# A change to a kernel

A Trainium2 kernel in raw Bass. Each change is traced through the code before it is run; then its result is given, and at the end why.

## The inputs

From the reference program:

~~~python
kernel_name = 'mk_prb_d1_jaxref_r8_18a394'
~~~

The reference program's inputs, by name, type and shape:

~~~text
L0_attn_x: float32 [8, 512, 128]
L0_attn_c_attn_w: float32 [384, 128]
L0_attn_c_attn_b: float32 [384]
L0_attn_q2l_w: float32 [32, 8]
L0_attn_q2l_b: float32 [32]
L0_attn_kv2l_w: float32 [32, 8]
L0_attn_kv2l_b: float32 [32]
L0_attn_l2o_w: float32 [8, 32]
L0_attn_l2o_b: float32 [8]
L0_attn_wqk_w: float32 [32, 32]
L0_attn_wqk_b: float32 [32]
L0_attn_cproj_w: float32 [128, 128]
L0_attn_cproj_b: float32 [128]
L0_ffn_router_w: float32 [7, 128]
L0_ffn_routing_bias: float32 [7]
L0_ffn_sw1: float32 [352, 128]
L0_ffn_sw2: float32 [128, 352]
L0_ffn_sw3: float32 [352, 128]
L0_ffn_ew1: float32 [7, 352, 128]
L0_ffn_ew2: float32 [7, 128, 352]
L0_ffn_ew3: float32 [7, 352, 128]
~~~

## The kernel

This version passes the check below. Parts that the changes do not touch are left out, as marked.

~~~python
import numpy as np
import concourse.bass as bass
from concourse import mybir
from contextlib import ExitStack
F32 = mybir.dt.float32
F32R = mybir.dt.float32r
BF16 = mybir.dt.bfloat16
I32 = mybir.dt.int32
U32 = mybir.dt.uint32
ALU = mybir.AluOpType
ACT = mybir.ActivationFunctionType
AX = mybir.AxisListType
B, T, C = 8, 512, 128
H = 16
HD = C // H
L = 32
I = 352
E = 7
P = 128
N = B * T
NT = N // P
HG = P // L
G_PER_PAIR = H // HG
PAIRS = B // 2
PT = 2 * T
QT = T // P
STEPS = PAIRS * H
GROUPS = STEPS // HG
SLOTS = 6
KROWS = 3 * L
# ... lines 31 to 39 stand in the diff
TT = TC // P
CHUNKS = N // TC
CW = C + 4
YRING = 4
ETILES = NT + E - 1
# ... lines 45 to 50 stand in the diff
    cos = np.repeat(np.cos(ang), 2, axis=1).T
    sin = np.repeat(np.sin(ang), 2, axis=1).T
    sign = np.where(np.arange(L) % 2 == 0, -1.0, 1.0)[:, None]
    mask = np.zeros((P, T), np.float32)
    mask[:, T - P:] = np.where(np.arange(P)[None, :] <= np.arange(P)[:, None], 0.0, MASKED)
    sumsel = np.zeros((P, 2 * YW), np.float32)
    for q in range(4):
        for d in range(YW):
            sumsel[L * q + d, (q // 2) * YW + d] = 1.0
# ... lines 60 to 64 left out
    return {
        "pad": pad,
        "meta": meta,
        "ident": np.eye(P, dtype=np.float32),
# ... lines 69 to 71 left out
        "sumsel": sumsel,
# ... lines 73 to 78 left out
def build(nc, d, out):
    ctx = ExitStack()
    with ctx:
        def keep(name, shape, dt):
            return ctx.enter_context(nc.sbuf_tensor(name, shape, dt))
        def sem(name):
            return ctx.enter_context(nc.semaphore(name))
        bank = [ctx.enter_context(nc.psum_tensor(f"bank{i}", [P, 512], F32)) for i in range(8)]
        xn_rows = nc.dram_tensor("xn_rows", [N, C], F32, kind="Internal").ap()
        sorted_x = nc.dram_tensor("sorted_x", [ETABLE * P, CW], F32, kind="Internal").ap()
        ident = keep("ident_sb", [P, P], F32)
# ... lines 90 to 99 left out
        with attn_stack:
            def sb(name, shape, dt):
                return attn_stack.enter_context(nc.sbuf_tensor(name, shape, dt))
# ... lines 103 to 114 left out
            sumsel = sb("sumsel_sb", [P, 2 * YW], F32)
# ... lines 116 to 124 left out
            prologue(nc, d, bank, sem, ident, xnT, wf, biases, wqk, wqk_b, wvT, wout, const_row, cosr, sinr, mask,
                     sumsel, consts, meta, xn_rows, sorted_x)
            attention(nc, d, bank, sem, sb, shared_in, w13s, w2s, xres, mixed_out, consts, ident, xnT, pos, w_shared,
                      meta, tile_expert, xH, xL, wf, biases, wqk, wqk_b, wvT, wout, const_row, cosr, sinr, mask,
                      sumsel, xn_rows, sorted_x, out)
        experts(nc, d, bank, sem, shared_in, w13s, w2s, mixed_out, ident, xnT, w_shared, tile_expert, sorted_x,
                out)
def prologue(nc, d, bank, sem, ident, xnT, wf, biases, wqk, wqk_b, wvT, wout, const_row, cosr, sinr, mask, sumsel,
# ... lines 133 to 135 left out
    with tmp:
        def sb(name, shape, dt):
            return tmp.enter_context(nc.sbuf_tensor(name, shape, dt))
# ... lines 139 to 175 left out
        with nc.Block() as block:
# ... lines 177 to 228 left out
            def _(pe):
                def transposes(i):
                    for t in range(XB * i, XB * (i + 1)):
# ... lines 232 to 234 left out
                        nc.tensor.transpose(bank[t // 4 % 2][:, P * (t % 4):P * (t % 4 + 1)], x[:, t, :],
                                            ident[:]).then_inc(xt_ready, 1)
                def logits(i):
                    for t in range(XB * i, XB * (i + 1)):
                        if t % 4 == 0:
                            pe.wait_ge(xt_copied, t // 4 + 1)
                        last = nc.tensor.matmul(LG[:, E * t:E * (t + 1)], xnT[:, P * t:P * (t + 1)], routerT[:],
                                                start=True, stop=True, skip_group_check=True)
                    last.then_inc(logits_ready, 1)
# ... lines 244 to 248 left out
                for k in range(4):
                    for g in range(G_PER_PAIR):
                        first, n = k // 2, 2 if k == 2 else 1
                        at = k * G_PER_PAIR + g
                        step = 2 * G_PER_PAIR
                        dst = bank[2][:, at:at + 1] if n == 1 else bank[2][:, at:at + step + 1:step]
                        last = nc.tensor.matmul(dst, spread[:, k, P * g:P * (g + 1)], bqkv[:, first:first + n],
                                                start=True, stop=True, skip_group_check=True)
                last.then_inc(bias_ready, 1)
# ... lines 258 to 266 left out
            def _(dve):
                def norm_stats(i):
                    dve.wait_ge(x_in[i], 16)
                    for t in range(XB * i, XB * (i + 1)):
                        last = nc.vector.bn_stats(stats[:, t, :], x[:, t, :])
                    last.then_inc(stats_ready, 1)
                    dve.wait_ge(stats_ready, i + 1)
                    for t in range(XB * i, XB * (i + 1)):
                        last = nc.vector.bn_aggr(mv[:, t, :], stats[:, t, :])
                    last.then_inc(mean_ready, 1)
# ... lines 277 to 279 left out
                def normalise(i):
                    dve.wait_ge(sd_ready, i + 1)
                    nc.vector.reciprocal(rstd[:, XB * i:XB * (i + 1)], sd[:, XB * i:XB * (i + 1)]
                                         ).then_inc(rstd_ready, 1)
                    dve.wait_ge(rstd_ready, i + 1)
                    for t in range(XB * i, XB * (i + 1)):
                        nc.vector.tensor_scalar(x[:, t, :], x[:, t, :], mv[:, t, 0:1], rstd[:, t:t + 1],
                                                ALU.subtract, ALU.mult).then_inc(xn_ready, 1)
                def fold_rest(k):
                    dve.wait_ge(fold_high, k + 1)
                    nc.vector.tensor_tensor(wf[:, k, 1, :], bank[4 + k][:], wf[:, k, 0, :].bitcast(F32),
                                            ALU.subtract).then_inc(fold_low, 1)
# ... lines 292 to 305 left out
def attention(nc, d, bank, sem, sb, shared_in, w13s, w2s, xres, mixed_out, consts, ident, xnT, pos, w_shared,
              meta, tile_expert, xH, xL, wf, biases, wqk, wqk_b, wvT, wout, const_row, cosr, sinr, mask, sumsel,
              xn_rows, sorted_x, out):
    Kst = sb("Kst", [P, SLOTS, PT], F32R)
    Qst = sb("Qst", [P, SLOTS, PT], F32R)
# ... lines 311 to 313 left out
    dQL = sb("dQL", [P, 2, PT], F32R)
    tk1 = sb("tk1", [P, PT], F32)
# ... lines 316 to 330 stand in the diff
    GC = G_PER_PAIR * C
    kvT = yn_flat[:, 0:GC].rearrange("p (g c) -> p g c", c=C)
# ... lines 333 to 343 left out
    before = sb("before", [P, E], F32)
# ... lines 345 to 350 left out
    posf = sb("posf", [P, NT], F32)
    small = sb("small", [P, NT], F32)
# ... lines 353 to 358 stand in the diff
    prefix_ready, routed, pos_ready = sem("prefix_ready"), sem("routed"), sem("pos_ready")
    meta_set = sem("meta_set")
    set_up = sem("set_up")
    y_clear = sem("y_clear")
    xh_ready, xl_ready = sem("xh_ready"), sem("xl_ready")
    pa_ready, pb_ready, pa_used, pb_used = sem("pa_ready"), sem("pb_ready"), sem("pa_used"), sem("pb_used")
    k_roped, q_roped, kh_ready, kl_ready, qh_ready = (sem("k_roped"), sem("q_roped"), sem("kh_ready"),
# ... lines 366 to 375 stand in the diff
    xres_in, xres_const = sem("xres_in"), sem("xres_const")
    row_in = [sem(f"row_in{i}") for i in range(4)]
    row_sorted = [sem(f"row_sorted{i}") for i in range(4)]
    FIRST, LAST = -2 * HG - 1, STEPS + 1
# ... lines 380 to 387 left out
    def split_pair(n):
        return (n + 9) // H if (n + 9) % H == 0 and (n + 9) // H < PAIRS else None
    def out_part(n):
        pair, part = n // H - 1, n % H - 1
        return (pair, part) if 0 <= pair < PAIRS - 1 and 0 <= part < 4 else (None, None)
# ... lines 393 to 396 left out
    with nc.Block() as block:
        @block.sync
        def _(sp):
# ... lines 400 to 404 left out
            for n in range(FIRST, LAST):
                r = n + 2
                if 0 <= r < NT:
                    if r >= 4:
                        sp.wait_ge(row_sorted[r % 4], 16 * (r // 4))
# ... lines 410 to 422 stand in the diff
                    if h == 0:
                        sp.wait_ge(kh_ready, 2 * G + 2)
                        sp.wait_ge(kl_ready, 2 * G + 2)
# ... lines 426 to 432 stand in the diff
                    for r, (kd, qd) in enumerate(((dKH, dQH), (dKL, dQH), (dKH, dQL))):
                        sp.dma_start(Kst[L * r:L * r + L, slot, :].bitcast(F32),
                                     kd[rows, G % 2, :].bitcast(F32)).then_inc(filled[slot], 16)
                        sp.dma_start(Qst[L * r:L * r + L, slot, :].bitcast(F32),
                                     qd[rows, G % 2, :].bitcast(F32)).then_inc(filled[slot], 16)
                if n % H == 7 and 0 <= n < STEPS:
                    pair = n // H
                    if pair:
                        sp.wait_ge(mixed_out, 16 * pair)
                    sp.dma_start(xres[:], d["x"][PT * pair:PT * (pair + 1), :].rearrange("(t p) c -> p t c", p=P)
                                 ).then_inc(xres_in, 16)
                pair, part = out_part(n)
                if part == 3:
                    sp.wait_ge(o_added, 2 * pair + 2)
                    sp.dma_start(out[PT * pair:PT * (pair + 1), :].rearrange("(t p) c -> p t c", p=P),
                                 xres[:]).then_inc(mixed_out, 16)
            for half in range(2):
                sp.wait_ge(o_added, 2 * (PAIRS - 1) + half + 1)
                rows = slice(PT * (PAIRS - 1) + T * half, PT * (PAIRS - 1) + T * (half + 1))
                sp.dma_start(out[rows, :].rearrange("(t p) c -> p t c", p=P),
                             xres[:, QT * half:QT * (half + 1), :]).then_inc(mixed_out, 16)
            for i in range(4):
                sp.wait_ge(row_sorted[i], 16 * (NT // 4))
        @block.gpsimd
        def _(pool):
# ... lines 458 to 470 stand in the diff
                    pool.wait_ge(pb_used, PB_USES * G + 4)
                    nc.gpsimd.tensor_tensor(tq1[:, T:PT], tq1[:, T:PT], tq2[:, T:PT], ALU.add).then_inc(q_roped, 1)
                if n % H == 11 and 0 <= n < STEPS:
                    pair = n // H
                    pool.wait_ge(xres_in, 16 * (pair + 1))
                    pool.wait_ge(wout_copied, 1)
                    nc.gpsimd.tensor_tensor(xres[:], xres[:], const_row[:].unsqueeze(1).to_broadcast([P, 2 * QT, C]),
                                            ALU.add).then_inc(xres_const, 1)
# ... lines 479 to 486 stand in the diff
                    pair = split_pair(n)
                    if pair is not None and j == 1:
                        pool.wait_ge(xh_ready, pair + 1)
                        nc.gpsimd.tensor_tensor(xL[:], xnT[:, PT * pair:PT * (pair + 1)], xH[:].bitcast(F32),
                                                ALU.subtract).then_inc(xl_ready, 1)
# ... lines 492 to 502 left out
                    if part == 3 and j >= 2:
# ... lines 504 to 509 left out
                        nc.gpsimd.tensor_tensor(dQL[:, G % 2, half], tq2[:, half], dQH[:, G % 2, half].bitcast(F32),
                                                ALU.subtract).then_inc(ql_ready, 1)
                    if part == 2 and j >= 2:
                        half = slice(T * (j - 2), T * (j - 1))
                        pool.wait_ge(kh_ready, 2 * G + j - 1)
                        nc.gpsimd.tensor_tensor(dKL[:, G % 2, half], tk1[:, half], dKH[:, G % 2, half].bitcast(F32),
                                                ALU.subtract).then_inc(kl_ready, 1)
                if 0 <= n < NT:
                    if n == 0:
                        pool.wait_ge(pos_ready, 1)
                        pool.wait_ge(set_up, 2)
# ... lines 521 to 528 left out
        def _(act):
            for n in range(FIRST, LAST):
                if n == ROUTE:
                    act.wait_ge(l_clipped, 1)
                    nc.scalar.activation(pr[:], lg[:], ACT.Exp, scale=-1.0).then_inc(neg_exp, 1)
                G, part = chunk(n)
                for i in range(8):
# ... lines 536 to 554 stand in the diff
                        nc.scalar.copy(ysb[:], Y[:]).then_inc(y_copied, 1)
                    pair, opart = out_part(n)
                    if opart in (0, 2) and i == 6:
                        act.wait_ge(ynT_ready, 2 * pair + opart // 2 + 1)
                        if 2 * pair + opart // 2:
                            act.wait_ge(out_ready, 2 * pair + opart // 2)
                        nc.scalar.copy(yT[:], M[:]).then_inc(ynT_copied, 1)
                    pair = split_pair(n)
                    if pair is not None and i == 2:
                        if pair:
                            act.wait_ge(pa_ready, pa_base(G_PER_PAIR * pair - 1) + 4)
                            act.wait_ge(pb_ready, PB_USES * (G_PER_PAIR * pair - 1) + 4)
                            act.wait_ge(xl_ready, pair)
                        nc.scalar.copy(xH[:], xnT[:, PT * pair:PT * (pair + 1)]).then_inc(xh_ready, 1)
                    if i in (1, 3) and part == 2:
                        f = i // 2
                        act.wait_ge(k_roped, 2 * G + f + 1)
                        if G >= 2 and f == 0:
                            for h in range(HG):
                                m = HG * (G - 2) + h
                                act.wait_ge(filled[m % SLOTS], 96 * (m // SLOTS + 1))
                        nc.scalar.copy(dKH[:, G % 2, T * f:T * (f + 1)], tk1[:, T * f:T * (f + 1)]
# ... lines 577 to 589 left out
                    if part == 3 and i == 7 and G % 2 == 0:
# ... lines 591 to 593 left out
                        nc.scalar.copy(v[:, G // 2 % 2, :, :, 0:HD].rearrange("p t h d -> p (t h) d"),
                                       PA[:].rearrange("p (t d) -> p t d", d=HD)).then_inc(pa_used, 1)
            for half in range(2):
                act.wait_ge(ynT_ready, 2 * (PAIRS - 1) + half + 1)
                if half == 0:
                    act.wait_ge(out_ready, 2 * (PAIRS - 1))
# ... lines 600 to 608 stand in the diff
                    pe.wait_ge(pos_ready, 1)
            def pv(m, js):
                head = m % (2 * HG)
                vs = v[:, m // (2 * HG) % 2].rearrange("p t h c -> p t (h c)")
                at = YW * head - (VW if m % 2 else 0)
                if js[0] == 0:
                    pe.wait_ge(pa_used, v_use(m // HG))
                    if m % 2 == 0:
                        if m:
                            pe.wait_ge(y_copied, m // 2)
                        else:
                            pe.wait_ge(y_clear, 1)
                            pe.wait_ge(set_up, 3)
# ... lines 622 to 631 stand in the diff
                    last.then_inc(pv_done, 1)
            def project(G, part, piece):
                g = G % G_PER_PAIR
# ... lines 635 to 648 left out
            for t in range(NT // 2, NT):
                last = nc.tensor.matmul(LG[:, E * t:E * (t + 1)], xnT[:, P * t:P * (t + 1)], routerT[:],
                                        start=True, stop=True, skip_group_check=True)
            last.then_inc(logits_ready, 1)
            for n in range(FIRST, LAST):
                G, part = chunk(n)
# ... lines 655 to 666 stand in the diff
                                             Kst[0:SROWS, n % SLOTS, T * b + P * j:T * b + P * (j + 1)],
# ... lines 668 to 676 stand in the diff
                            if k >= 2:
                                pe.wait_ge(s_max, k - 1)
                            nc.tensor.matmul(S[b][:, 0:w],
# ... lines 680 to 694 stand in the diff
                            last = nc.tensor.transpose(M[:, P * t:P * (t + 1)], yn[:, pair % 2, 2 * opart + t, :],
                                                       ident[:])
                        last.then_inc(ynT_ready, 1)
                        issued["yt"] += 1
                    if opart in (1, 3) and slot == 2:
                        m_free()
                        for t in range(QT):
                            last = nc.tensor.matmul(M[:, C * t:C * (t + 1)], yT[:, P * t:P * (t + 1)], wout[:],
                                                    start=True, stop=True, skip_group_check=True)
                        last.then_inc(out_ready, 1)
# ... lines 705 to 710 stand in the diff
                        if f == 0:
                            pe.wait_ge(pa_used, pa_base(G) + 4)
                        else:
# ... lines 714 to 716 left out
                    if part == 3 and slot >= 2 and G % 2 == 0:
                        pe.wait_ge(pa_used, pa_base(G) + 5)
                        for t in range(QT * (slot - 2), QT * (slot - 1)):
                            tok = PT * (G // G_PER_PAIR) + P * t
                            g = G % G_PER_PAIR
                            last = nc.tensor.matmul(PA[:, 2 * HG * HD * t:2 * HG * HD * (t + 1)],
                                                    xnT[:, tok:tok + P],
                                                    wvT[:, HG * HD * g:HG * HD * (g + 2)], start=True, stop=True,
                                                    skip_group_check=True)
                        if slot == 3:
                            last.then_inc(pa_ready, 1)
                if n == FIRST:
                    pe.wait_ge(out_in, 16 * 5)
                    for g in range(G_PER_PAIR):
                        last = nc.tensor.matmul(M[:, 0:C], oproj[:, g, :], kvT[:, g, :], start=(g == 0),
                                                stop=(g == G_PER_PAIR - 1), skip_group_check=True)
                    last.then_inc(m1_ready, 1)
                if n == FIRST + 1:
                    pe.wait_ge(m1_copied, 1)
                    for g in range(G_PER_PAIR):
                        at = 4 * G_PER_PAIR + g
                        last = nc.tensor.matmul(M[:, C:C + 1], oproj[:, g, :], biases[:, at:at + 1],
                                                start=(g == 0), stop=(g == G_PER_PAIR - 1), skip_group_check=True)
                    last.then_inc(o_ready, 1)
                if n == FIRST + 2:
                    pe.wait_ge(o_spread, 2)
                    nc.tensor.matmul(M[:, 2 * C:3 * C], m1T, cprojT, start=True, stop=True, skip_group_check=True)
                    nc.tensor.matmul(M[:, 3 * C:4 * C], o_rep, cprojT, start=True, stop=True,
                                     skip_group_check=True).then_inc(wout_ready, 1)
                if n == ROUTE + 1:
                    pe.wait_ge(onehot_ready, 1)
                    pe.wait_ge(wout_copied, 1)
                    nc.tensor.matmul(M[:, 0:E * NT], tri[:], oh[:].rearrange("p e t -> p (e t)"),
# ... lines 750 to 765 stand in the diff
            pe.wait_ge(s_max, 8 * STEPS)
            for half in range(2):
                for t in range(QT):
                    last = nc.tensor.transpose((PA, PB)[half][:, P * t:P * (t + 1)],
                                               yn[:, (PAIRS - 1) % 2, QT * half + t, :], ident[:])
                last.then_inc(ynT_ready, 1)
            for half in range(2):
                pe.wait_ge(ynT_copied, 2 * (PAIRS - 1) + half + 1)
                for t in range(QT):
                    last = nc.tensor.matmul(S[half][:, C * t:C * (t + 1)], (yT, tk1)[half][:, P * t:P * (t + 1)],
                                            wout[:], start=True, stop=True, skip_group_check=True)
                last.then_inc(out_ready, 1)
        @block.vector
        def _(dve):
# ... lines 780 to 785 left out
            def choose_expert():
                dve.wait_ge(logits_ready, 3)
                chain(nc.vector.tensor_tensor(lg[:], LG[:, 0:E * NT].rearrange("p (t e) -> p e t", e=E),
                                              router_b[:].unsqueeze(2).to_broadcast([P, E, NT]), ALU.add))
# ... lines 790 to 792 left out
                chain(nc.vector.reciprocal(pr[:], pr[:]))
                chain(nc.vector.tensor_reduce(pm[:], pr[:].rearrange("p e t -> p t e"), AX.X, ALU.max))
                chain(nc.vector.tensor_tensor(oh[:], pr[:], pm[:].unsqueeze(1).to_broadcast([P, E, NT]),
                                              ALU.is_equal))
                chain(nc.vector.tensor_tensor(oh[:], oh[:], rank[:].unsqueeze(2).to_broadcast([P, E, NT]), ALU.mult))
                chain(nc.vector.tensor_reduce(ms[:], oh[:].rearrange("p e t -> p t e"), AX.X, ALU.max))
                nc.vector.tensor_tensor(oh[:], oh[:], ms[:].unsqueeze(1).to_broadcast([P, E, NT]),
# ... lines 800 to 824 left out
            def token_slots():
# ... lines 826 to 833 left out
                chain(nc.vector.tensor_tensor(cum[:], cum[:], oh[:], ALU.mult))
# ... lines 835 to 837 left out
            def rope(G, part, piece):
# ... lines 839 to 852 left out
                if ab == 0:
                    dve.wait_ge(pa_ready, pa_base(G) + 2 * part + f + 1)
                    nc.vector.scalar_tensor_tensor(t1[:, xs], PA[:], bias, cosr[:], ALU.add, ALU.mult
                                                   ).then_inc(pa_used, 1)
                else:
                    dve.wait_ge(pb_ready, PB_USES * G + 2 * part + f + 1)
                    nc.vector.scalar_tensor_tensor(t2[:, xs], PB[:], bias, sinr[:], ALU.add, ALU.mult
                                                   ).then_inc(pb_used, 1)
            for n in range(FIRST, LAST):
# ... lines 862 to 868 left out
                    token_slots()
                G, part = chunk(n)
# ... lines 871 to 881 stand in the diff
                                                       ).then_inc(s_max, 1)
                    pair, opart = out_part(n)
                    if opart in (1, 3) and i == 5:
                        dve.wait_ge(out_ready, 2 * pair + opart // 2 + 1)
                        dve.wait_ge(xres_const, pair + 1)
                        half = xres[:, 2 * (opart - 1):2 * (opart - 1) + QT, :].rearrange("p t c -> p (t c)")
# ... lines 888 to 904 stand in the diff
                if n == FIRST + 1:
                    dve.wait_ge(o_ready, 1)
                    nc.vector.tensor_tensor(o_col, M[:, C:C + 1], out_b, ALU.add).then_inc(o_spread, 1)
                    dve.wait_ge(o_spread, 1)
                    nc.vector.tensor_scalar(o_rep, ones[:], o_col, None, ALU.mult).then_inc(o_spread, 1)
                if n == FIRST + 2:
# ... lines 911 to 928 stand in the diff
                rows = xres[:, QT * half:QT * (half + 1), :].rearrange("p t c -> p (t c)")
                nc.vector.tensor_tensor(rows, rows, S[half][:], ALU.add).then_inc(o_added, 1)
def experts(nc, d, bank, sem, shared_in, w13s, w2s, mixed_out, ident, xnT, w_shared, tile_expert, sorted_x,
            out):
    tmp = ExitStack()
    with tmp:
        def sb(name, shape, dt):
            return tmp.enter_context(nc.sbuf_tensor(name, shape, dt))
# ... lines 937 to 961 left out
        gT_ready, gT_copied, y_ready, y_copied = (sem("gT_ready"), sem("gT_copied"), sem("ye_ready"),
# ... lines 963 to 968 left out
        XT, Y, GT, SY = bank[4], bank[5], bank[6:8], bank[6:8]
# ... lines 970 to 972 left out
        with nc.Block() as block:
# ... lines 974 to 989 left out
            def _(pool):
# ... lines 991 to 996 left out
                for t in range(ETILES):
                    pool.wait_ge(y_copied, t + 1)
# ... lines 999 to 1056 left out
            def _(pe):
# ... lines 1058 to 1061 left out
                def shared_hidden(c):
                    pe.wait_ge(xc_low, c + 1)
                    for k in range(3):
# ... lines 1065 to 1067 left out
                        for half in range(2):
                            cols = slice(half * I + P * k, half * I + P * k + IC[k])
                            last = split_product(bank[2 * (u % 2) + half][0:IC[k], :], w13sH[:, cols],
                                                 w13sL[:, cols], xcH[:, c % 2, :], xcL[:, c % 2, :])
                        last.then_inc(sh_ready, 1)
                def shared_out(c):
# ... lines 1074 to 1076 left out
                    for t in range(TT):
                        for k in range(3):
                            last = nc.tensor.matmul(SY[c % 2][:, C * t:C * (t + 1)],
                                                    hT[0:IC[k], c % 2, k, P * t:P * (t + 1)],
                                                    w2s[0:IC[k], k, :], start=(k == 0), stop=(k == 2),
                                                    skip_group_check=True)
# ... lines 1083 to 1100 left out
                for t in range(ETILES + 2):
                    if t < ETILES:
# ... lines 1103 to 1109 left out
                        for half in range(2):
                            cols = slice(I * half, I * (half + 1))
                            last = split_product(bank[2 * (t % 2) + half][:, 0:I], xsH[:, t % 2, :], xsL[:, t % 2, :],
# ... lines 1113 to 1116 left out
                    if 1 <= t <= ETILES:
# ... lines 1118 to 1123 left out
                        for k in range(3):
                            last = nc.tensor.transpose(GT[u % 2][0:IC[k], P * k:P * (k + 1)],
                                                       gg[:, u % 2, P * k:P * k + IC[k]], ident[:])
                        last.then_inc(gT_ready, 1)
                    if t >= 2:
# ... lines 1129 to 1132 left out
                        for k in range(3):
                            last = nc.tensor.matmul(Y[:, P * (u % 2):P * (u % 2 + 1)], gT[0:IC[k], u % 2, k, :],
# ... lines 1135 to 1138 left out
            def _(dve):
# ... lines 1140 to 1170 left out
                def shared_add(c):
                    dve.wait_ge(so_ready, c + 1)
                    for t in range(TT * c, TT * (c + 1)):
                        last = nc.vector.scalar_tensor_tensor(
# ... lines 1175 to 1255 left out
~~~

## The check

Each version is built for the chip and then run in the instruction-level simulator with its race detector on. The run must end, and the outputs must be finite and agree with the reference within bounds. A version can fail by a data race, a semaphore race, a deadlock, NaN or inf, wrong values, a read of memory that it has not written, or a refusal by the build. The simulator fills memory that was never written with NaN and refuses most reads of bytes that still belong to an earlier tile.

## Change 1, to the kernel above

~~~diff
--- before.py
+++ after.py
@@ -31,9 +31,8 @@
 SROWS = KROWS + 2
 VW = HD + 1
 YW = 2 * VW
-PW = [T, T, T // 2, P]
-POFF = [0, T, 2 * T, 2 * T + T // 2]
-PCOLS = sum(PW)
+PW = [T - P * j for j in range(QT)]
+PCOLS = T + P
 IC = [P, P, I - 2 * P]
 PB_USES = 5
 TC = 512
@@ -45,6 +44,10 @@
 ETABLE = ETILES + 2
 MASKED = -3.0e38
 SCALE = float(L) ** -0.5
+def key_tile(b, slot):
+    return slot if b == 0 else QT - 1 - slot
+def prob_at(b, j):
+    return (j if b == 0 else QT - 1 - j), (0 if 2 * PW[j] < PCOLS else PCOLS - PW[j])
 def shape_constants():
     inv = (1.0 / np.float32(10000.0) ** (np.arange(0, L, 2, dtype=np.float32) / np.float32(L))).astype(np.float32)
     ang = np.outer(np.arange(T, dtype=np.float32), inv).astype(np.float32)
@@ -316,15 +319,14 @@
     tq1 = sb("tq1", [P, PT], F32)
     tk2 = sb("tk2", [P, PT], F32)
     tq2 = sb("tq2", [P, PT], F32)
-    prob = sb("prob", [P, 2, 2, PCOLS], F32)
+    prob = sb("prob", [P, 2, QT, PCOLS], F32)
     v = sb("v", [P, 2, 2 * QT, 2 * HG, YW], F32)
     ysb = sb("ysb", [P, T], F32)
     yn = sb("yn", [P, 2, 2 * QT, C], F32)
     yT = sb("yT", [C, QT * P], F32)
     scratch = sb("scratch", [P, 2, T], BF16)
     mx = sb("mx", [P, 2, 2 * QT], F32)
-    nm = sb("nm", [P, 2, 4 * QT], F32R)
-    nmT = sb("nmT", [4 * QT, 2, P], F32R)
+    mxT = sb("mxT", [2 * QT, 2, 2, P], F32R)
     rz = sb("rz", [P, 2 * QT, 2], F32)
     xrow = sb("xrow", [P, 4, CW], F32)
     yn_flat = yn[:].rearrange("p a t c -> p (a t c)")
@@ -353,6 +355,7 @@
     S = bank[0:2]
     ST = bank[2:4]
     Y, PA, PB, M = bank[4], bank[5], bank[6], bank[7]
+    MXT = M[0:2 * QT, 0:P]
     l_clipped, neg_exp, onehot_ready = sem("l_clipped"), sem("neg_exp"), sem("onehot_ready")
     out_in, m1_ready, m1_copied, o_ready = sem("out_in"), sem("m1_ready"), sem("m1_copied"), sem("o_ready")
     o_spread, wout_ready, wout_copied = sem("o_spread"), sem("wout_ready"), sem("wout_copied")
@@ -366,10 +369,9 @@
                                                       sem("kl_ready"), sem("qh_ready"))
     ql_ready = sem("ql_ready")
     filled = [sem(f"filled{i}") for i in range(SLOTS)]
-    neg_in = [sem(f"neg_in{i}") for i in range(2)]
+    mx_in = [sem(f"mx_in{i}") for i in range(2)]
     s_ready, s_max = sem("s_ready"), sem("s_max")
-    neg_high, neg_ready, negT_ready, negT_copied = (sem("neg_high"), sem("neg_ready"), sem("negT_ready"),
-                                                    sem("negT_copied"))
+    mxT_ready, mxT_high, mxT_copied = sem("mxT_ready"), sem("mxT_high"), sem("mxT_copied")
     st_ready, exp_done, cut_done, pv_done = sem("st_ready"), sem("exp_done"), sem("cut_done"), sem("pv_done")
     y_copied, z_ready, rz_ready, z_used = sem("y_copied"), sem("z_ready"), sem("rz_ready"), sem("z_used")
     ynT_ready, ynT_copied, out_ready, o_added = sem("ynT_ready"), sem("ynT_copied"), sem("out_ready"), sem("o_added")
@@ -410,13 +412,14 @@
                     sp.dma_start(xrow[:, r % 4, 0:C], xn_rows[P * r:P * (r + 1), :]).then_inc(row_in[r % 4], 16)
                 m = n + 1
                 if 0 <= m < STEPS:
-                    sp.wait_ge(negT_copied, m + 1)
+                    sp.wait_ge(mxT_copied, m + 1)
                     if m < 2:
-                        sp.wait_ge(set_up, 5)
+                        sp.wait_ge(set_up, 3)
                     if m >= SLOTS:
                         sp.wait_ge(st_ready, 8 * (m - SLOTS) + 8)
-                    sp.dma_start(Qst[KROWS:SROWS, m % SLOTS, :].bitcast(F32), nmT[:, m % 2, :].bitcast(F32)
-                                 ).then_inc(neg_in[m % 2], 16)
+                    for hl in range(2):
+                        sp.dma_start(Qst[KROWS + hl:KROWS + hl + 1, m % SLOTS, :].bitcast(F32),
+                                     mxT[:, m % 2, hl, :].bitcast(F32)).then_inc(mx_in[m % 2], 16)
                 m = n + HG
                 if 0 <= m < STEPS:
                     G, h, slot = m // HG, m % HG, m % SLOTS
@@ -426,7 +429,7 @@
                         sp.wait_ge(qh_ready, 2 * G + 2)
                         sp.wait_ge(ql_ready, 2 * G + 2)
                     if m == 0:
-                        sp.wait_ge(set_up, 5)
+                        sp.wait_ge(set_up, 3)
                     if m >= SLOTS:
                         sp.wait_ge(st_ready, 8 * (m - SLOTS) + 8)
                     rows = slice(L * h, L * h + L)
@@ -458,13 +461,11 @@
             for n in range(FIRST, LAST):
                 if n == FIRST + 1:
                     pool.wait_ge(xl_ready, 1)
-                    nc.gpsimd.memset(Kst[KROWS:P, :, :].bitcast(F32), 1.0).then_inc(set_up, 1)
+                    nc.gpsimd.memset(Kst[KROWS:P, :, :].bitcast(F32), -1.0).then_inc(set_up, 1)
                     pool.wait_ge(set_up, 1)
                     nc.gpsimd.memset(xrow[:, :, C + 2:CW], 0.0)
                     nc.gpsimd.memset(v[:, :, :, :, HD:VW], 1.0).then_inc(set_up, 1)
                     nc.gpsimd.memset(v[:, :, :, :, VW:YW], 0.0).then_inc(set_up, 1)
-                    for par in range(2):
-                        nc.gpsimd.memset(prob[:, par, :, POFF[1]:POFF[1] + P], 0.0).then_inc(set_up, 1)
                 G, part = chunk(n)
                 if part == 3:
                     pool.wait_ge(pa_used, pa_base(G) + 4)
@@ -479,8 +480,8 @@
                 for j in range(QT):
                     if 0 <= n < STEPS:
                         pool.wait_ge(exp_done, 8 * n + 2 * j + 2)
-                        at = POFF[j] + (P if j == 1 else 0)
-                        diag = prob[:, n % 2, :, at:at + P]
+                        step = min(PW[j], PCOLS - PW[j])
+                        diag = prob[:, n % 2, j, 0:2 * step].rearrange("p (b k) -> p b k", b=2)[:, :, 0:P]
                         nc.gpsimd.affine_select(out=diag, in_=diag, compare_op=ALU.is_ge, fill=0.0, base=0,
                                                 pattern=[[0, 2], [1, P]], channel_multiplier=-1
                                                 ).then_inc(cut_done, 1)
@@ -536,19 +537,20 @@
                     if 0 <= n < STEPS:
                         if i == 0 and n >= 2:
                             act.wait_ge(pv_done, n - 1)
-                        j, b = i // 2, i % 2
+                        b = i % 2
+                        j = key_tile(b, i // 2)
                         act.wait_ge(st_ready, 8 * n + i + 1)
                         lo, q0 = P * j, min(P * j, T - 2 * P)
-                        at = POFF[j] + (P if j == 1 else 0)
-                        nc.scalar.activation(prob[:, n % 2, b, at:at + T - lo], ST[i % 2][:, lo - q0:T - q0],
+                        cell, at = prob_at(b, j)
+                        nc.scalar.activation(prob[:, n % 2, cell, at:at + PW[j]], ST[i % 2][:, lo - q0:T - q0],
                                              ACT.Exp, scale=SCALE).then_inc(exp_done, 1)
                     m = n + 1
-                    if i == 3 and 0 <= m < STEPS:
-                        act.wait_ge(negT_ready, m + 1)
+                    if i == 1 and 0 <= m < STEPS:
+                        act.wait_ge(mxT_ready, m + 1)
                         if m >= 2:
-                            act.wait_ge(neg_in[m % 2], 16 * (m // 2))
-                        nc.scalar.copy(nmT[:, m % 2, :], M[0:4 * QT, 0:P]).then_inc(negT_copied, 1)
-                    if i == 5 and 0 <= n - 1 < STEPS and n % 2 == 0:
+                            act.wait_ge(mx_in[m % 2], 32 * (m // 2))
+                        nc.scalar.copy(mxT[:, m % 2, 0, :], MXT).then_inc(mxT_high, 1)
+                    if i == 4 and 0 <= n - 1 < STEPS and n % 2 == 0:
                         act.wait_ge(pv_done, n)
                         if n >= 4:
                             act.wait_ge(z_ready, n // 2 - 1)
@@ -600,9 +602,9 @@
                 nc.scalar.copy((yT, tk1)[half][:, 0:T], (PA, PB)[half][:]).then_inc(ynT_copied, 1)
         @block.tensor
         def _(pe):
-            issued = {"neg": 0, "z": 0, "yt": 0, "o": 0}
+            issued = {"mx": 0, "z": 0, "yt": 0, "o": 0}
             def m_free():
-                for key, s in (("neg", negT_copied), ("z", z_used), ("yt", ynT_copied), ("o", o_added)):
+                for key, s in (("mx", mxT_copied), ("z", z_used), ("yt", ynT_copied), ("o", o_added)):
                     if issued[key]:
                         pe.wait_ge(s, issued[key])
                 if not issued["z"]:
@@ -622,10 +624,11 @@
                 pe.wait_ge(cut_done, 4 * m + js[-1] + 1)
                 for j in js:
                     for b in range(2):
-                        q = 2 * b + j % 2
+                        q = 2 * b + (j in (1, 2))
                         c0 = T - PW[j]
+                        cell, at_p = prob_at(b, j)
                         last = nc.tensor.matmul(Y[L * q:L * q + YW, c0:T], vs[:, QT * b + j, at:at + YW],
-                                                prob[:, m % 2, b, POFF[j]:POFF[j] + PW[j]],
+                                                prob[:, m % 2, cell, at_p:at_p + PW[j]],
                                                 start=(j < 2 and m % 2 == 0), stop=(j >= 2 and m % 2 == 1),
                                                 skip_group_check=True)
                 if js[-1] == QT - 1:
@@ -655,12 +658,12 @@
                 pair, opart = out_part(n)
                 for slot in range(QT):
                     if 0 <= n < STEPS:
-                        j = slot
-                        q0 = min(P * j, T - 2 * P)
                         for b in range(2):
-                            k = 8 * n + 2 * j + b
+                            j = key_tile(b, slot)
+                            q0 = min(P * j, T - 2 * P)
+                            k = 8 * n + 2 * slot + b
                             if slot == 0 and b == 0:
-                                pe.wait_ge(neg_in[n % 2], 16 * (n // 2 + 1))
+                                pe.wait_ge(mx_in[n % 2], 32 * (n // 2 + 1))
                             if k >= 2:
                                 pe.wait_ge(exp_done, k - 1)
                             nc.tensor.matmul(ST[b][:, 0:T - q0],
@@ -668,9 +671,10 @@
                                              Qst[0:SROWS, n % SLOTS, T * b + q0:T * (b + 1)],
                                              start=True, stop=True).then_inc(st_ready, 1)
                     if 0 <= n + 2 < STEPS:
-                        m, q = n + 2, QT - 1 - slot
-                        w = max(P * (q + 1), 2 * P)
+                        m = n + 2
                         for b in range(2):
+                            q = QT - 1 - key_tile(b, slot)
+                            w = max(P * (q + 1), 2 * P)
                             k = 8 * m + 2 * slot + b
                             if slot == 0 and b == 0:
                                 pe.wait_ge(filled[m % SLOTS], 96 * (m // SLOTS + 1))
@@ -680,15 +684,14 @@
                                              Qst[0:KROWS, m % SLOTS, T * b + P * q:T * b + P * (q + 1)],
                                              Kst[0:KROWS, m % SLOTS, T * b:T * b + w],
                                              start=True, stop=True).then_inc(s_ready, 1)
-                    if slot == 1 and 0 <= n + 1 < STEPS:
+                    if slot == 0 and 0 <= n + 1 < STEPS:
                         m = n + 1
-                        pe.wait_ge(neg_ready, m + 1)
+                        pe.wait_ge(s_max, 8 * m + 8)
                         m_free()
-                        nc.tensor.transpose(M[0:4 * QT, 0:P], nm[:, m % 2, :].bitcast(F32), ident[:]
-                                            ).then_inc(negT_ready, 1)
-                        issued["neg"] += 1
-                    if slot in (1, 2) and 0 <= n - 1 < STEPS:
-                        pv(n - 1, ((0, 1), (2, 3))[slot - 1])
+                        nc.tensor.transpose(MXT, mx[:, m % 2, :], ident[:]).then_inc(mxT_ready, 1)
+                        issued["mx"] += 1
+                    if slot == 1 and 0 <= n - 1 < STEPS:
+                        pv(n - 1, (0, 1, 2, 3))
                     if opart in (0, 2) and slot == 2:
                         m_free()
                         for t in range(QT):
@@ -705,6 +708,16 @@
                         issued["o"] += 1
                     if (part, slot) in PIECES:
                         project(G, *PIECES[part, slot])
+                    if slot == 2 and 0 <= n - 1 < STEPS and n % 2 == 0:
+                        pe.wait_ge(y_copied, n // 2)
+                        m_free()
+                        Z = M[:, 0:2 * YW * QT].rearrange("p (b q c) -> p q b c", b=2, q=QT)
+                        for q in range(QT):
+                            last = nc.tensor.matmul(Z[:, q], ysb[:, P * q:P * (q + 1)],
+                                                    sumsel[:].rearrange("p (b c) -> p b c", b=2), start=True, stop=True,
+                                                    skip_group_check=True)
+                        last.then_inc(z_ready, 1)
+                        issued["z"] += 1
                     if part == 3 and slot in (0, 1):
                         f = slot
                         pe.wait_ge(q_roped, 2 * G + f + 1)
@@ -750,16 +763,6 @@
                                      start=True, stop=True, skip_group_check=True)
                     nc.tensor.matmul(M[:, 2 * P:2 * P + E * NT], ones[:], oh[:].rearrange("p e t -> p (e t)"),
                                      start=True, stop=True, skip_group_check=True).then_inc(prefix_ready, 1)
-                if 0 <= n - 1 < STEPS and n % 2 == 0:
-                    pe.wait_ge(y_copied, n // 2)
-                    m_free()
-                    Z = M[:, 0:2 * YW * QT].rearrange("p (b q c) -> p q b c", b=2, q=QT)
-                    for q in range(QT):
-                        last = nc.tensor.matmul(Z[:, q], ysb[:, P * q:P * (q + 1)],
-                                                sumsel[:].rearrange("p (b c) -> p b c", b=2), start=True, stop=True,
-                                                skip_group_check=True)
-                    last.then_inc(z_ready, 1)
-                    issued["z"] += 1
             pe.wait_ge(z_used, STEPS // 2)
             pe.wait_ge(pa_used, pa_base(GROUPS))
             pe.wait_ge(pb_used, PB_USES * GROUPS)
@@ -871,11 +874,14 @@
                 for i in range(8):
                     if 0 <= n + 2 < STEPS:
                         m = n + 2
-                        b, q = i % 2, QT - 1 - i // 2
+                        b = i % 2
+                        q = QT - 1 - key_tile(b, i // 2)
                         w = P * (q + 1)
                         dve.wait_ge(s_ready, 8 * m + i + 1)
                         if 8 * m + i >= 2:
                             dve.wait_ge(s_max, 8 * m + i - 1)
+                        if i == 0 and m >= 2:
+                            dve.wait_ge(mxT_ready, m - 1)
                         nc.vector.tensor_tensor_reduce(scratch[:, i % 2, 0:w], S[i % 2][:, 0:w], mask[:, T - w:T],
                                                        1.0, MASKED, ALU.add, ALU.max,
                                                        mx[:, m % 2, QT * b + q:QT * b + q + 1]
@@ -888,17 +894,24 @@
                         nc.vector.tensor_tensor(half, half, M[:], ALU.add).then_inc(o_added, 1)
                     if (part, i) in ROPES:
                         rope(G, *ROPES[part, i])
-                if 0 <= n + 2 < STEPS:
-                    m = n + 2
-                    dve.wait_ge(s_max, 8 * m + 8)
-                    if m >= 2:
-                        dve.wait_ge(negT_ready, m - 1)
-                    nc.vector.tensor_scalar(nm[:, m % 2, 0:2 * QT], mx[:, m % 2, :], -1.0, None, ALU.mult
-                                            ).then_inc(neg_high, 1)
-                    dve.wait_ge(neg_high, m + 1)
-                    nc.vector.scalar_tensor_tensor(nm[:, m % 2, 2 * QT:4 * QT], mx[:, m % 2, :], -1.0,
-                                                   nm[:, m % 2, 0:2 * QT].bitcast(F32), ALU.mult, ALU.subtract
-                                                   ).then_inc(neg_ready, 1)
+                    if i == 6 and 0 <= n - 1 < STEPS and n % 2 == 0:
+                        m = n - 2
+                        Z = M[:, 0:2 * YW * QT].rearrange("p (t h c) -> p t h c", t=2 * QT, h=2)
+                        dve.wait_ge(z_ready, n // 2)
+                        nc.vector.reciprocal(rz[:], Z[:, :, :, HD]).then_inc(rz_ready, 1)
+                        dve.wait_ge(rz_ready, n // 2)
+                        pair, head = m // H, m % H
+                        if head == 0 and pair >= 2:
+                            dve.wait_ge(ynT_ready, 2 * (pair - 1))
+                        o = yn[:, pair % 2, :, HD * head:HD * (head + 2)].rearrange("p t (h d) -> p t h d", h=2)
+                        nc.vector.tensor_tensor(o, Z[:, :, :, 0:HD], rz[:].unsqueeze(3).to_broadcast([P, 2 * QT, 2, HD]),
+                                                ALU.mult).then_inc(z_used, 1)
+                    m = n + 1
+                    if i == 1 and 0 <= m < STEPS:
+                        dve.wait_ge(mxT_high, m + 1)
+                        nc.vector.tensor_tensor(mxT[:, m % 2, 1, :], MXT,
+                                                mxT[:, m % 2, 0, :].bitcast(F32), ALU.subtract
+                                                ).then_inc(mxT_copied, 1)
                 if n == FIRST:
                     dve.wait_ge(m1_ready, 1)
                     nc.vector.tensor_copy(m1T, M[:, 0:C]).then_inc(m1_copied, 1)
@@ -911,18 +924,6 @@
                     dve.wait_ge(wout_ready, 1)
                     nc.vector.tensor_copy(wout[:], M[:, 2 * C:3 * C])
                     nc.vector.tensor_tensor(const_row[:], M[:, 3 * C:4 * C], cproj_b, ALU.add).then_inc(wout_copied, 1)
-                if 0 <= n - 1 < STEPS and n % 2 == 0:
-                    m = n - 2
-                    Z = M[:, 0:2 * YW * QT].rearrange("p (t h c) -> p t h c", t=2 * QT, h=2)
-                    dve.wait_ge(z_ready, n // 2)
-                    nc.vector.reciprocal(rz[:], Z[:, :, :, HD]).then_inc(rz_ready, 1)
-                    dve.wait_ge(rz_ready, n // 2)
-                    pair, head = m // H, m % H
-                    if head == 0 and pair >= 2:
-                        dve.wait_ge(ynT_ready, 2 * (pair - 1))
-                    o = yn[:, pair % 2, :, HD * head:HD * (head + 2)].rearrange("p t (h d) -> p t h d", h=2)
-                    nc.vector.tensor_tensor(o, Z[:, :, :, 0:HD], rz[:].unsqueeze(3).to_broadcast([P, 2 * QT, 2, HD]),
-                                            ALU.mult).then_inc(z_used, 1)
             dve.wait_ge(xres_const, PAIRS)
             for half in range(2):
                 dve.wait_ge(out_ready, 2 * (PAIRS - 1) + half + 1)
~~~

### Trace

**Step 1. Hunks in order.**
- Constants: `PW` becomes [512, 384, 256, 128], `PCOLS` 640, `POFF` goes.
- `key_tile` and `prob_at` are added: batch 1 walks key tiles backwards.
- `prob` becomes [P,2,4,640]; `nm`, `nmT` go; `mxT` [8,2,2,P] F32R arrives.
- `MXT` aliases `M[0:8, 0:128]` (bank 7).
- Semaphores: `mx_in`, `mxT_ready/high/copied` replace the neg ones.
- SP: two DMAs per step into Qst rows 96 and 97; `set_up` 5 becomes 3.
- Pool: Kst memset -1.0, prob memsets removed, `affine_select` re-addressed.
- ACT: exp placement, mxT copy at i=1, Y copy at i=4.
- PE: one pv call, ST and S order, transpose at slot 0, Z at slot 2.
- DVE: reduce order, wait on `mxT_ready`, Z at i=6, low part at i=1.

**Step 2. Do the prob pieces overlap?** `prob_at` gives at=128, 256, 0, 0 for j=0..3, with cell j for b=0 and 3-j for b=1. Cell 0 holds b0/j0 at 128:640 and b1/j3 at 0:128. Cell 1 holds b0/j1 at 256:640 and b1/j2 at 0:256. Cell 2 holds b0/j2 at 0:256 and b1/j1 at 256:640. Cell 3 holds b0/j3 at 0:128 and b1/j0 at 128:640. All are disjoint and fully written. ACT reads `ST[i % 2][:, lo - q0:T - q0]`; for j=3 that is 128:256, width 128 = PW[3].

**Step 3. Does the mask hit the diagonals?** `step` is 128, 256, 256, 128. For cell 0, 0:256 split in two gives blocks at 0 and 128, the starts of both pieces. For cell 1, blocks stand at 0 and 256. Cells 2 and 3 match likewise. The wait `8 * n + 2 * j + 2` covers i=2j and 2j+1, the two exps that write cell j. pv waits for `4 * m + 4` cuts, and ACT reuses the parity after `pv_done` n-1.

**Step 4. Y accumulation without the zero block.** `q = 2 * b + (j in (1, 2))`: the first quadrant takes j0 on columns 0:512 and j3 on 384:512; the second takes j1 on 128:512 and j2 on 256:512. The starts are j0 and j1, one per quadrant, and each later tile lands inside the columns its start wrote. By the Trainium skill's PSUM page, `first_mm` clears bits over bank × quadrants and not data, so groups in different quadrants are independent.

What of columns 0:128 in quadrants 1 and 3? Before, j=1 wrote them from zeros. Now no matmul does, while `nc.scalar.copy(ysb[:], Y[:])` reads them and `sumsel` adds them. They must be zero from the start. `pe.wait_ge(y_clear, 1)` at m=0 points to a clear of Y; its lines are left out. Rows 18 to 31 of each quadrant are also never written by pv and are copied too, which fits a clear of the whole bank. In the printed code only pv writes Y afterwards, so zeros would stay. This is a dependence on an unseen line, not a fault shown.

**Step 5. The max path.** The ST product now has Kst rows 96, 97 = -1 against high and low of mx, giving -(hi+lo), as before with the sign moved. mx column QT*b+q lands in Qst column T*b+P*q: [8,128] flattened is 1024 elements, the row's length. The low part subtracts an SBUF F32 view from `MXT`: one PSUM input, start partition 0, which is legal. ACT and DVE both read bank 7, but DVE waits for `mxT_high` m+1, so they do not collide.

**Step 6. Reuse of mx and mxT.** At step n DVE writes mx for m=n+2 after `mxT_ready` ≥ m-1 = n+1, the transpose of step n's max. At m=2 that is count 1, from m=0. PE reads only after `s_max` 8m+8. ACT writes mxT for m≥2 after `mx_in` ≥ 32*(m//2), both DMAs of m-2; DVE's low half follows through `mxT_high`. SP issues after `mxT_copied` m+1, hence after both halves.

Can two steps share a `mx_in` count? The DMAs for m+2 are issued only after ACT saw the full count for m, so a wait at a multiple of 32 has one meaning. Two unordered DMAs of one step do no harm, since only the total is waited for.

**Step 7. Bank 7 in a step, n=2.** Slot 0: ST, S, then the transpose for m=3 after `m_free`. ACT i=1 copies, DVE i=1 subtracts and increments `mxT_copied`. Slot 1: pv(1). Slot 2: Z after `y_copied` 1 and `m_free`. DVE i=6 reads Z; slot 0 of n=3 waits for `z_used`. With opart 1 or 3 (n%16 = 2, 4), the out matmul comes earlier in slot 2, and Z's `m_free` waits for `o_added` from DVE i=5.

**Step 8. Can these waits form a ring?** Z at slot 2 needs ACT through i=4, which needs st_ready 8n+5, already issued in slot 2, and pv_done n from slot 1. ACT's tails up to i=3 were already required before slot 3, whose ST waits for exp_done 8n+5; no printed PE increment between Z and slot 3 feeds them. DVE i=5 needs S of slot 2 b=1, issued before. DVE i=1 needs ACT i=1, which needs st_ready 8n+2 and the slot 0 transpose, whose `s_max` came from step n-1. The ropes' tables are left out, but slot 2's S already waited for DVE i=2, so the i=1 rope had to pass there anyway. No ring appears.

**Step 9. Ends.** The first transpose is n=-1, m=0, with S for it from n=-2 and `pos_ready` awaited in `m_free`, as one slot later before. At n=64, pv(63) runs in slot 1, the Y copy waits for pv_done 64, and Z is the 32nd, matching `z_used` ≥ 32. odd-n ynT transposes wait for the prior Z through `m_free`.

**Step 10. Reduce, set_up, space.** S uses q=3-key_tile in PE and DVE alike; w agrees. `set_up` now totals 3 and no printed wait asks for more. prob shrinks by 2048 bytes, nm and nmT free 1152, mxT takes 2048: a net decrease.

**Step 11. Weighing.** No printed line shows a fault. The riskiest new access is the copy of Y columns 0:128 in quadrants 1 and 3, guarded by `pe.wait_ge(y_clear, 1)`; if the clear were partial, wrong values would come first. The forecast is a pass.

Verdict before the run: it passes the check (chance of passing: 83 in 100).

### Result

The version passed the check. It also gave the right result on a Trainium2 chip.

## Why change 1 passed

A near version failed with a data race:

~~~text
PsumBankConflict: PSUM bank conflict (core 0): PE WRITE(bank7) and the earlier DVE READ(bank7) both use PSUM bank 7, partitions 0-31, and nothing orders them: the earlier instruction is DVE instruction #258 and engine PE is only synchronized with DVE instructions through #257.
Prior Instruction I-8520 : DVE Reciprocal wait:S[z_ready]>=1 out=[dt.float32@rz_set:[[16, 128], [1, 16]]] in=[dt.float32@bank7_set+8:[[512, 128], [9, 16]]]  update:S[rz_ready]++1
[cut]
~~~

From that version to this one (the hunks that bear on the fault; 4 others are left out):

~~~diff
--- before.py
+++ after.py
@@ -356,5 +356,5 @@
     ST = bank[2:4]
     Y, PA, PB, M = bank[4], bank[5], bank[6], bank[7]
-    MXT = M[0:2 * QT, T - P:T]
+    MXT = M[0:2 * QT, 0:P]
     l_clipped, neg_exp, onehot_ready = sem("l_clipped"), sem("neg_exp"), sem("onehot_ready")
     out_in, m1_ready, m1_copied, o_ready = sem("out_in"), sem("m1_ready"), sem("m1_copied"), sem("o_ready")
@@ -604,7 +604,7 @@
         def _(pe):
             issued = {"mx": 0, "z": 0, "yt": 0, "o": 0}
-            def m_free(*users):
+            def m_free():
                 for key, s in (("mx", mxT_copied), ("z", z_used), ("yt", ynT_copied), ("o", o_added)):
-                    if key in users and issued[key]:
+                    if issued[key]:
                         pe.wait_ge(s, issued[key])
                 if not issued["z"]:
@@ -688,5 +688,5 @@
                         m = n + 1
                         pe.wait_ge(s_max, 8 * m + 8)
-                        m_free("mx", "yt", "o")
+                        m_free()
                         nc.tensor.transpose(MXT, mx[:, m % 2, :], ident[:]).then_inc(mxT_ready, 1)
                         issued["mx"] += 1
@@ -754,14 +764,4 @@
                     nc.tensor.matmul(M[:, 2 * P:2 * P + E * NT], ones[:], oh[:].rearrange("p e t -> p (e t)"),
                                      start=True, stop=True, skip_group_check=True).then_inc(prefix_ready, 1)
-                if 0 <= n - 1 < STEPS and n % 2 == 0:
-                    pe.wait_ge(y_copied, n // 2)
-                    m_free("z", "yt", "o")
-                    Z = M[:, 0:2 * YW * QT].rearrange("p (b q c) -> p q b c", b=2, q=QT)
-                    for q in range(QT):
-                        last = nc.tensor.matmul(Z[:, q], ysb[:, P * q:P * (q + 1)],
-                                                sumsel[:].rearrange("p (b c) -> p b c", b=2), start=True, stop=True,
-                                                skip_group_check=True)
-                    last.then_inc(z_ready, 1)
-                    issued["z"] += 1
             pe.wait_ge(z_used, STEPS // 2)
             pe.wait_ge(pa_used, pa_base(GROUPS))
@@ -913,16 +925,4 @@
                     nc.vector.tensor_copy(wout[:], M[:, 2 * C:3 * C])
                     nc.vector.tensor_tensor(const_row[:], M[:, 3 * C:4 * C], cproj_b, ALU.add).then_inc(wout_copied, 1)
-                if 0 <= n - 1 < STEPS and n % 2 == 0:
-                    m = n - 2
-                    Z = M[:, 0:2 * YW * QT].rearrange("p (t h c) -> p t h c", t=2 * QT, h=2)
-                    dve.wait_ge(z_ready, n // 2)
-                    nc.vector.reciprocal(rz[:], Z[:, :, :, HD]).then_inc(rz_ready, 1)
-                    dve.wait_ge(rz_ready, n // 2)
-                    pair, head = m // H, m % H
-                    if head == 0 and pair >= 2:
-                        dve.wait_ge(ynT_ready, 2 * (pair - 1))
-                    o = yn[:, pair % 2, :, HD * head:HD * (head + 2)].rearrange("p t (h d) -> p t h d", h=2)
-                    nc.vector.tensor_tensor(o, Z[:, :, :, 0:HD], rz[:].unsqueeze(3).to_broadcast([P, 2 * QT, 2, HD]),
-                                            ALU.mult).then_inc(z_used, 1)
             dve.wait_ge(xres_const, PAIRS)
             for half in range(2):
~~~

The likeliest break was bank 7, where `M` holds `MXT`, Z and the out-projection results. PE may not overwrite the bank while DVE still reads Z. One line that prevents it is `if issued[key]:` in `m_free()`, which now waits on every user, `z_used` included, before `nc.tensor.transpose(MXT, ...)`.

The near version called `m_free("mx", "yt", "o")` there and put `MXT` at columns 384:512, apart from Z in columns 0:144. Both Z blocks stood at the end of the step; in the version that passed, DVE's Z at i=6 comes before the i=7 reduce, so the transpose's wait on `s_max` orders that read as well. After Z of n=2, the transpose of n=3 waited for `s_max` 40 and `mxT_copied` 4; DVE raises both before its Z reciprocal. Nothing held PE for that read. The message names DVE #258, a Reciprocal on bank 7 waiting for `z_ready` 1, with PE synchronized only through #257. It does not name the PE instruction; the transpose is likely, being the only printed caller that leaves out "z".

The deciding rule is in the message and the Trainium skill's PSUM page: two engines conflict per bank and 32-partition quadrant, disjoint columns included. This version passed in the simulator and on the chip. The near version on a chip: not run.

The trace in hindsight. One clause of step 10 is false: "w agrees" fails at q=0, where PE writes 256 columns of S and DVE reads 128 of them; no harm follows, since DVE reads only columns that PE wrote. Step 7 decided it: "slot 0 of n=3 waits for `z_used`", the very order that the near version lacked. Step 11 ranked the Y columns 0:128 as riskier, and step 4 rested on the left-out clear behind `y_clear`; the pass settles that doubt for this version. Step 8 rested partly on left-out rope tables: it followed only the i=1 rope, while Z's wait on `o_added` also passes DVE i=3 and i=4. The pass shows that no ring arises there either. The recounted numbers hold: 32 Z products, `set_up` 3, and 1152 bytes less per partition.

To carry over. When several products share one PSUM bank, check that each PE write waits for every other engine's last read of that bank and quadrant; separate columns do not replace the wait.
